# A change to a kernel

A Trainium2 kernel in raw Bass. Each change is traced through the code before it is run; then its result is given, and at the end why.

## The inputs

From the reference program:

~~~python
kernel_name = 'mk_rec_standalone_d1_rec_r8_39ba68'
~~~

The reference program's inputs, by name, type and shape:

~~~text
r_user_emb: float32 [2048, 16]
r_seq1_emb: float32 [2048, 200, 16]
r_target1_emb: float32 [2048, 16]
r_seq2_emb: float32 [2048, 200, 16]
r_target2_emb: float32 [2048, 16]
r_seq1_len: int32 [2048]
r_seq2_len: int32 [2048]
L0_rec_aW1: float32 [64, 16]
L0_rec_ab1: float32 [16]
L0_rec_aal1: float32 [16]
L0_rec_aW2: float32 [16, 8]
L0_rec_ab2: float32 [8]
L0_rec_aal2: float32 [8]
L0_rec_aW3: float32 [8, 1]
L0_rec_ab3: float32 [1]
L0_rec_mW1: float32 [80, 32]
L0_rec_mb1: float32 [32]
L0_rec_mal1: float32 [32]
L0_rec_mW2: float32 [32, 16]
L0_rec_mb2: float32 [16]
L0_rec_mal2: float32 [16]
L0_rec_mW3: float32 [16, 1]
L0_rec_mb3: float32 [1]
~~~

## The kernel

This version passes the check below. Parts that the changes do not touch are left out, as marked.

~~~python
from contextlib import ExitStack
import numpy as np
import concourse.bass as bass
from concourse import mybir
F32 = mybir.dt.float32
BF16 = mybir.dt.bfloat16
I32 = mybir.dt.int32
U16 = mybir.dt.uint16
ALU = mybir.AluOpType
ACT = mybir.ActivationFunctionType
AX_X = mybir.AxisListType.X
P = 128
B, L, D = 2048, 200, 16
AH1, AH2 = 16, 8
MH1, MH2 = 32, 16
TU = 64
NT = 2 * B // TU
NG, NU = 8, 8
# ... lines 19 to 21 left out
AJ = AH1 + AH2
PARTS = 3
NI, NA = 4, 2
NK = L // (NA * NI)
NC = 4
# ... lines 27 to 30 left out
TW, TC, TM = 3, 3, 2
RW, RC, RM = 2, 2, 3
# ... lines 33 to 36 left out
T_HEAD = [0, NT // 2 - 4, NT // 2]
HCOLS = [NU * t for t in T_HEAD]
C_G8 = 0
C_G16 = C_G8 + 8
C_G32 = C_G16 + 4
C_SEL = C_G32 + 4
C_M8 = C_SEL + 3
C_E16 = C_M8 + 64
C_ONE = C_E16 + P
C_IOTA = C_ONE + 256
C_END = C_IOTA + L
K_W16B = 0
K_W16A = K_W16B + 4 * AH1 + AH2 + 2
K_W8 = K_W16A + 2
K_W32 = K_W8 + 3
K_MW1 = K_W32 + MH2 + 2
# ... lines 53 to 56 left out
R_MW3, R_MB2, R_AL1, R_MAL2 = R_W2 + AH2, R_W2 + AH2 + 1, R_W2 + AH2 + 2, R_W2 + AH2 + 3
N16 = R_MAL2 + 1
A_2, A_M1, A_M2 = range(3)
def shape_constants():
    p = np.arange(P)
    big = np.zeros((P, C_END), np.float32)
# ... lines 63 to 72 left out
    for x in range(2):
        for part in range(PARTS):
            for y in range(2):
                hot[64 * x + PARTS * y + part, y] = 1
    hot_bits = hot.reshape(P, -1).astype(np.uint16) * np.uint16(0x3F80)
    return big, rep, hot_bits
def build(nc, tokens_t, tokens_r, targets, lens, heads, params, cbig, chot, y_out):
    bias1_dram = nc.dram_tensor("bias1_parts", (2, 2, PARTS, NT, 4 * 64), BF16).ap()
    bias2_dram = nc.dram_tensor("bias2_parts", (2, 2, PARTS, 2 * NT, 64), BF16).ap()
    mask_dram = nc.dram_tensor("mask_rows", (2, NG, NT, HC), BF16).ap()
    with ExitStack() as ctx:
        def sb(name, shape, dt=F32):
            return ctx.enter_context(nc.sbuf_tensor(name, shape, dt))
        def psum(name, shape):
            return ctx.enter_context(nc.psum_tensor(name, shape, F32))
        def sem(name):
            return ctx.enter_context(nc.semaphore(name))
        big = sb("big", [P, C_END])
        hot = sb("hot", [P, W2C], BF16)
        w16 = sb("w16", [P, N16])
        w2r = sb("w2r", [P, AH2 + 4])
        k8 = sb("k8", [P, 3])
        w32 = sb("w32", [P, MH2 + 2])
        mw1 = sb("mw1", [P, 5, MH1])
        b1r = sb("b1r", [P, AH1 + 2])
        mb_raw = sb("mb_raw", [65, MH1 + MH2])
        mb_rows = sb("mb_rows", [65, 2, P])
        lens2 = sb("lens2", [P, 4, NG], I32)
        lensf = sb("lensf", [P, 4, NG])
        tT = sb("tT", [P, NT * NU])
        UT = sb("UT", [P, 2, NT // 4, NU])
        Dall = sb("Dall", [P, 3, AJ])
        A16 = sb("A16", [AH1, AH2])
        diag_b2 = sb("diag_b2", [AH2, AH2])
        TS4 = sb("TS4", [AH1, 4, P])
        cadd = sb("cadd", [P, AH2])
        BDc = sb("BDc", [P, NG * AJ])
        cadd4 = sb("cadd4", [P, 4 * AH1])
        Cf1 = sb("Cf1", [P, 2, 256])
        C3a = sb("C3a", [P, 2, PARTS, 256], BF16)
        Cf2 = sb("Cf2", [P, 2, 2, 2, 32])
        C3b = sb("C3b", [P, 2, 2, PARTS, 64], BF16)
        beta1 = sb("beta1", [P, 1])
        W2b = sb("W2b", [P, AH2])
        BD2 = sb("BD2", [P, 32])
        al = sb("al", [P, 3])
        beta = sb("beta", [P, 3])
        is_one = sb("is_one", [P, 3])
        inv_beta = sb("inv_beta", [P, 3])
        ratio = sb("ratio", [P, 3])
        w3b = sb("w3b", [P, 1])
        W3s = sb("W3s", [P, 64])
        b3p = sb("b3p", [P, PARTS], BF16)
        b3r = sb("b3r", [P, 2])
        b3t = sb("b3t", [P, PARTS])
# ... lines 128 to 136 left out
        Mc = sb("Mc", [P, 2, 4, 2, 2 * L], BF16)
        pooled = sb("pooled", [P, NT * NU])
        X = sb("X", [P, RX, COLS])
        cb1 = sb("cb1", [P, RC, TC, 256], BF16)
        cb2 = sb("cb2", [P, RC, TC, P], BF16)
        Wt = sb("Wt", [P, 2, AJ * NU])
        Wc = sb("Wc", [P, RS, TW, AJ * NU])
        W = sb("W", [P, RW, TW, 3, 4, AH2 * NU])
        M2 = sb("M2", [P, RM, TM, HC], BF16)
# ... lines 146 to 149 left out
        junk = sb("junk", [P, NU, L])
        g1 = sb("g1", [P, 2, 256])
        h1 = sb("h1", [P, 2, 256])
        g2 = sb("g2", [P, 256])
        h2 = sb("h2", [P, 256])
        yt = sb("yt", [NG, 256])
        yo = sb("yo", [NG, 2, NT // 4, NU])
        x1 = psum("x1", [P, 2, 512])
        x2 = psum("x2", [P, 2, 512])
        sc = psum("sc", [P, 4, 512])
        big_in, hot_in, w16_in, k8_in, w32_in, mw1_in, b1_in, mb_in, lens_in, targets_in, users_in = (
            sem(n) for n in ("big_in", "hot_in", "w16_in", "k8_in", "w32_in", "mw1_in", "b1_in", "mb_in", "lens_in",
                             "targets_in", "users_in"))
        x_in = [sem(f"x_in{k}") for k in range(RX)]
# ... lines 164 to 171 stand in the diff
        first_w, bdc1_ready, c1_done = sem("first_w"), sem("bdc1_ready"), sem("c1_done")
        wt_ready, head_scaled, lin2_done, mb_ready = (
            sem(n) for n in ("wt_ready", "head_scaled", "lin2_done", "mb_ready"))
        c2_evac, c3a_ready, c3b_ready, zeroed, bd2_ready, w3_ready, mask_ready, m_ready = (
            sem(n) for n in ("c2_evac", "c3a_ready", "c3b_ready", "zeroed", "bd2_ready", "w3_ready", "mask_ready",
                             "m_ready"))
        wc_ready, l1_done, silu1_done, x2_done, silu2_done, h2_done, hm_done, sc_done, ttr_done = (
            sem(n) for n in ("wc_ready", "l1_done", "silu1_done", "x2_done", "silu2_done", "h2_done", "hm_done",
                             "sc_done", "ttr_done"))
        hid1_done, hid2_done, hid3_done, hsilu1, hsilu2, hgate1, hgate2, ytanh, y_ready = (
            sem(n) for n in ("hid1_done", "hid2_done", "hid3_done", "hsilu1", "hsilu2", "hgate1", "hgate2", "ytanh",
# ... lines 183 to 188 stand in the diff
        block = ctx.enter_context(nc.Block())
        def store_rows(queue, n, j):
            lo, hi = T_HEAD[n] // 2, T_HEAD[n + 1] // 2
            for z in range(2):
# ... lines 193 to 198 stand in the diff
                sp.dma_start(X[:, t % RX, :], tokens_t[t]).then_inc(x_in[t % RX], 16)
            def load_biases(group, part):
                k, t, ts = group % RC, group * TC, min(TC, NT - group * TC)
                for r in range(2):
                    if part == 0:
                        sp.dma_start(cb1[64 * r:64 * r + 2 * PARTS, k, 0:ts], bias1_dram[:, r, :, t:t + ts]
                                     ).then_inc(cb_in[k], 16)
                    else:
                        sp.dma_start(cb2[64 * r:64 * r + 2 * PARTS, k, 0:ts], bias2_dram[r, :, :, 2 * t:2 * t + 2 * ts]
                                     ).then_inc(cb_in[k], 16)
            def spread_weights(group, half):
                k, ts = group % RW, min(TW, NT - group * TW)
                sp.wait_ge(wc_ready, min(NT, TW * group + TW))
                for g in range(4 * half, 4 * half + 4):
                    sp.dma_start(W[16 * g:16 * g + 16, k, 0:ts, :, g % 4].rearrange("p t m n -> p (t m) n"),
                                 Wc[16 * g:16 * g + 16, group % RS, 0:ts].rearrange("p t (m n) -> p (t m) n", m=3)
                                 ).then_inc(w_in[k], 16)
            def load_masks(group):
                k, t = group % RM, group * TM
# ... lines 218 to 283 stand in the diff
                group, half = s // TW + 1, s % TW
                if 2 <= group and group * TW < NT and half < 2:
                    if half == 0:
# ... lines 287 to 328 stand in the diff
                        act.wait_ge(l1_done, 2 * s + a + 1)
                        if s >= 2:
# ... lines 331 to 336 stand in the diff
                        if t >= 2:
                            act.wait_ge(h2_done, 2 * t - 2)
                        for b in range(2):
                            nc.scalar.activation(G2[:, t % 2, b * W2C:b * W2C + W2C], x2[:, b, 0:W2C],
                                                 ACT.Silu).then_inc(silu2_done, 1)
            act.wait_ge(mb_in, 48)
            for r in range(2):
                nc.scalar.activation(mb_rows[64 * r:64 * r + 1, 0, :].rearrange("o (g h) -> o g h", h=MH1),
                                     mb_raw[64 * r:64 * r + 1, 0:MH1].unsqueeze(1).to_broadcast([1, 4, MH1]),
                                     ACT.Identity).then_inc(mb_ready, 1)
            nc.scalar.activation(mb_rows[0:1, 1, :].rearrange("o (g h) -> o g h", h=MH2),
                                 mb_raw[0:1, MH1:].unsqueeze(1).to_broadcast([1, 8, MH2]),
                                 ACT.Identity).then_inc(mb_ready, 1)
# ... lines 350 to 357 left out
            for n in range(2):
                cols = slice(HCOLS[n], HCOLS[n + 1])
                act.wait_ge(hid3_done, n + 1)
                nc.scalar.activation(yt[:, cols], hid3[n], ACT.Tanh, bias=mb3h[0:NG, 0:1],
# ... lines 362 to 366 left out
        def _(dve):
            count = [0]
            def chain(ins):
                count[0] += 1
                ins.then_inc(dve_chain, 1)
                dve.wait_ge(dve_chain, count[0])
            nc.vector.memset(cb1[:].rearrange("p k t m -> p (k t m)").bitcast(F32), 0.0).then_inc(zeroed, 1)
            nc.vector.memset(cb2[:].rearrange("p k t m -> p (k t m)").bitcast(F32), 0.0).then_inc(zeroed, 1)
            dve.wait_ge(w16_in, 16)
            nc.vector.tensor_tensor(Dall[:, 0, 0:AH1], w16[:, AH1:2 * AH1], w16[:, 2 * AH1:3 * AH1], ALU.subtract)
            nc.vector.tensor_copy(Dall[:, 1, 0:AH1], w16[:, 3 * AH1:4 * AH1])
            chain(nc.vector.tensor_tensor(Dall[:, 2, 0:AH1], w16[:, 0:AH1], w16[:, 2 * AH1:3 * AH1], ALU.add))
            nc.vector.tensor_scalar(A16[:], w16[0:AH1, R_W2:R_W2 + AH2], w16[0:AH1, R_AL1:R_AL1 + 1], None, ALU.mult)
            dve.wait_ge(big_in, 16)
            dve.wait_ge(k8_in, 16)
            nc.vector.tensor_scalar(diag_b2[:], big[0:AH2, C_E16:C_E16 + AH2], k8[0:AH2, 1:2], None,
                                    ALU.mult).then_inc(dall_ready, 1)
            for m in range(2):
                wide = [P, 2, 4, AH2]
                ins = nc.vector.tensor_tensor(
                    BDc[:, 0:NG * AH1].rearrange("p (r m g k) -> p m r g k", r=2, m=2, g=4)[:, m],
# ... lines 388 to 430 stand in the diff
                chain(nc.vector.tensor_tensor(beta[:, lo:hi], beta[:, lo:hi], is_one[:, lo:hi], ALU.add))
                chain(nc.vector.reciprocal(inv_beta[:, lo:hi], beta[:, lo:hi]))
                chain(nc.vector.tensor_tensor(ratio[:, lo:hi], al[:, lo:hi], inv_beta[:, lo:hi], ALU.mult))
            chain(nc.vector.tensor_copy(al[:, A_2:A_2 + 1], k8[:, 0:1]))
# ... lines 435 to 440 stand in the diff
                if part < PARTS - 1:
                    chain(nc.vector.tensor_tensor(b3r[:, 0:1], b3r[:, 0:1], b3p[:, part:part + 1], ALU.subtract))
            chain(nc.vector.tensor_tensor(b3t[:], big[:, C_SEL:C_SEL + PARTS], b3p[:], ALU.mult))
            chain(nc.vector.reduce_sum(b3c[:], b3t[:], AX_X))
            nc.vector.tensor_scalar(b3s[:], big[:, C_M8:C_M8 + 64], b3c[:, 0:1], None, ALU.mult).then_inc(w3_ready, 1)
            def head_parameters():
                dve.wait_ge(w32_in, 16)
                nc.vector.tensor_copy(al[:, A_M1:A_M1 + 1], w32[:, MH2 + 1:MH2 + 2])
                chain(nc.vector.tensor_copy(al[:, A_M2:A_M2 + 1], w16[:, R_MAL2:R_MAL2 + 1]))
                gate_scales(A_M1, A_M2 + 1)
                nc.vector.tensor_scalar(W2m[:], w32[:, 0:MH2], beta[:, A_M1:A_M1 + 1], None, ALU.mult)
                nc.vector.tensor_tensor(w3m[:], w16[:, R_MW3:R_MW3 + 1], beta[:, A_M2:A_M2 + 1], ALU.mult)
                nc.vector.tensor_scalar(mb3h[:], b1r[:, AH1 + 1:AH1 + 2], 0.5, None, ALU.mult).then_inc(head_scaled, 1)
            for s in range(1, NT + 2):
                t = s - 1
                if t < NT:
                    if t >= 2:
                        dve.wait_ge(hm_done, t - 1)
                    for b in range(2):
                        half = slice(b * W2C, b * W2C + W2C)
                        dve.wait_ge(silu2_done, 2 * t + b + 1)
                        nc.vector.scalar_tensor_tensor(
                            out=H2[:, t % 2, half], in0=x2[:, b, 0:W2C], scalar=ratio[:, A_2:A_2 + 1],
                            in1=G2[:, t % 2, half], op0=ALU.mult, op1=ALU.add).then_inc(h2_done, 1)
                t = s - 2
                if t >= 0:
                    dve.wait_ge(sc_done, t + 1)
                    for u in range(NU):
                        a, b, c = u // 4, u // 2 % 2, u % 2
                        last = nc.vector.tensor_tensor_reduce(
                            out=junk[:, u], in0=sc[:, 2 * c + a, b * L:b * L + L], in1=X[:, t % RX, u * L:u * L + L],
# ... lines 472 to 478 stand in the diff
                dve.wait_ge(hsilu1, n + 1)
                nc.vector.scalar_tensor_tensor(
                    out=h1[:, :, cols], in0=hid1[n], scalar=ratio[:, A_M1:A_M1 + 1],
                    in1=g1[:, :, cols], op0=ALU.mult, op1=ALU.add).then_inc(hgate1, 1)
            for n in range(2):
                cols = slice(HCOLS[n], HCOLS[n + 1])
                dve.wait_ge(hsilu2, n + 1)
                nc.vector.scalar_tensor_tensor(
                    out=h2[:, cols], in0=hid2[n], scalar=ratio[:, A_M2:A_M2 + 1],
                    in1=g2[:, cols], op0=ALU.mult, op1=ALU.add).then_inc(hgate2, 1)
            for n in range(2):
                cols = slice(HCOLS[n], HCOLS[n + 1])
                dve.wait_ge(ytanh, n + 1)
                nc.vector.tensor_scalar(
                    yo[:, :, T_HEAD[n] // 2:T_HEAD[n + 1] // 2, :].rearrange("p z t u -> p t z u"),
                    yt[:, cols].rearrange("p (t z u) -> p t z u", z=2, u=NU), 0.5, 0.5, ALU.mult,
                    ALU.add).then_inc(y_ready, 1)
        @block.gpsimd
        def _(pool):
            nc.gpsimd.memset(W[:, 1:].rearrange("p k t m g n -> p (k t m g n)"), 0.0).then_inc(zeroed, 1)
            def user_weights(t):
                group = t // TW
                if t >= 2:
                    pool.wait_ge(wc_ready, t - 1)
                if t == RS * TW:
                    pool.wait_ge(first_w, TW)
                elif group > RS:
                    pool.wait_ge(w_in[(group - RS) % RW], 16 * NG * loads_of_weights(group - RS))
                of_users = tT[:].rearrange("p (v t c) -> p t v c", v=4, c=2)[:, t].unsqueeze(1)
                wide = [P, AJ, 4, 2]
                nc.gpsimd.tensor_tensor(
                    Wt[:, t % 2, :].rearrange("p (j v c) -> p j v c", v=4, c=2), of_users.to_broadcast(wide),
                    Dall[:, 1, :].unsqueeze(2).unsqueeze(3).to_broadcast(wide), ALU.mult).then_inc(wt_ready, 1)
                pool.wait_ge(wt_ready, t + 1)
                nc.gpsimd.tensor_tensor(
                    Wc[:, group % RS, t % TW, :].rearrange("p (j u) -> p j u", u=NU), Wt[:, t % 2, :].rearrange("p (j u) -> p j u", u=NU),
                    Dall[:, 0, :].unsqueeze(2).to_broadcast([P, AJ, NU]), ALU.add).then_inc(wc_ready, 1)
            def head_weights():
                pool.wait_ge(mw1_in, 5 * 16)
                for x in range(5):
                    nc.gpsimd.tensor_tensor(
                        M1[:, x, :].rearrange("p (g h) -> p g h", g=4),
                        big[:, C_G16:C_G16 + 4].unsqueeze(2).to_broadcast([P, 4, MH1]),
                        mw1[:, x, :].unsqueeze(1).to_broadcast([P, 4, MH1]), ALU.mult).then_inc(m_ready, 1)
                pool.wait_ge(head_scaled, 1)
                nc.gpsimd.tensor_tensor(
                    M2h[:].rearrange("p (g h) -> p g h", g=4),
                    big[:, C_G32:C_G32 + 4].unsqueeze(2).to_broadcast([P, 4, MH2]),
# ... lines 527 to 548 stand in the diff
            for t in range(NT):
                pool.wait_ge(m_in[t // TM % RM], 16 * (t // TM // RM + 1))
                pool.wait_ge(h2_done, 2 * t + 2)
                if t >= 2:
                    pool.wait_ge(sc_done, t - 1)
                nc.gpsimd.tensor_tensor(Hm[:, t % 2], H2[:, t % 2], M2[:, t // TM % RM, t % TM],
                                        ALU.mult).then_inc(hm_done, 1)
                for _ in range(2):
# ... lines 557 to 563 stand in the diff
            mm = nc.tensor.matmul
            whole = dict(start=True, stop=True)
            one = big[0:1, C_ONE:C_ONE + 256]
            pe.wait_ge(dall_ready, 1)
            for m in range(3):
                mm(x1[0:AH1, 0, m * P:m * P + P], Dall[0:AH1, m, 0:AH1], big[0:AH1, C_E16:C_E16 + P], **whole)
            pe.wait_ge(b1_in, 16)
            mm(x1[0:AH1, 0, 3 * P:4 * P], b1r[0:1, 0:AH1], one[:, 0:P], **whole).then_inc(t_done, 1)
            pe.wait_ge(targets_in, 16)
            pe.wait_ge(bdc1_ready, 1)
            for v in range(4):
                last = mm(sc[:, v, 0:P], tT[:, v * P:v * P + P], BDc[:, 0:P], **whole)
            last.then_inc(c1_done, 1)
            pe.wait_ge(ts_ready, 1)
            for m in range(4):
                mm(x1[:, 1, m * AH2:m * AH2 + AH2], TS4[:, m, :], A16[:], start=True, stop=m < 3)
            mm(x1[:, 1, 3 * AH2:4 * AH2], big[0:AH2, C_ONE:C_ONE + P], diag_b2[:], start=False,
               stop=True).then_inc(small_done, 1)
            pe.wait_ge(bdc_ready, 1)
            for v in range(4):
                last = mm(x2[:, v % 2, 64 * (v // 2):64 * (v // 2) + 64], tT[:, v * P:v * P + P], BDc[:, P:], **whole)
            last.then_inc(c_done, 1)
            pe.wait_ge(hot_in, 16)
            def weights(t, r, u, lo, hi):
                return W[64 * r:64 * r + 64, t // TW % RW, t % TW, lo:hi].rearrange("p m g (k u) -> p (m g k) u",
                                                                                     u=NU)[:, :, u]
            def layer1_narrow(t, a):
                for b in range(2):
                    for m in range(2):
                        at, col = 64 * b + 32 * m, 128 * a + 64 * b + 32 * m
# ... lines 594 to 596 left out
                for c in range(2):
                    for b in range(2):
                        for m in range(2):
                            at, u = 64 * b + 32 * m, 4 * a + 2 * b + c
                            for r in range(2):
                                last = mm(x1[at:at + 32, r, c * L:c * L + L], weights(t, r, u, m, m + 1),
                                          X[64 * r:64 * r + 64, t % RX, u * L:u * L + L], start=False, stop=c == 1,
                                          skip_group_check=True)
                last.then_inc(l1_done, 1)
            def layer1_wide(t, a):
# ... lines 607 to 612 left out
                for c in range(2):
                    for b in range(2):
                        u = 4 * a + 2 * b + c
                        for r in range(2):
                            last = mm(x1[64 * b:64 * b + 64, r, c * L:c * L + L], weights(t, r, u, 0, 2),
                                      X[64 * r:64 * r + 64, t % RX, u * L:u * L + L], start=False, stop=c == 1,
                                      skip_group_check=True)
                last.then_inc(l1_done, 1)
            def linear2(t, r, b, **flags):
                for c in range(2):
                    for a in range(2):
                        q, u = 2 * c + a, 4 * a + 2 * b + c
                        last = mm(x2[32 * q:32 * q + 32, b, r * L:r * L + L], weights(t, r, u, 2, 3),
                           X[64 * r:64 * r + 64, t % RX, u * L:u * L + L], skip_group_check=True, **flags)
                return last
            def layer2_crossed(t):
                for r in range(2):
                    last = linear2(t, r, 1 - r, start=True, stop=False)
                last.then_inc(lin2_done, 1)
            def layer2(t):
# ... lines 633 to 639 left out
                for c in range(2):
                    for a in range(2):
                        q = 2 * c + a
                        for b in range(2):
                            last = mm(x2[32 * q:32 * q + 32, b, 0:W2C].rearrange("p (r l) -> p r l", r=2),
# ... lines 645 to 647 left out
                last.then_inc(x2_done, 1)
            def score(t):
# ... lines 650 to 655 left out
                for r in range(2):
                    for q in range(4):
                        last = mm(sc[64 * r:64 * r + 64, q, 0:W2C].rearrange("p (b l) -> p b l", b=2),
# ... lines 659 to 661 left out
                last.then_inc(sc_done, 1)
            def head1(n, terms):
                half = slice(T_HEAD[n] // 2, T_HEAD[n + 1] // 2)
# ... lines 665 to 669 left out
                for x in terms:
                    for r in range(2):
# ... lines 672 to 681 left out
                        last = mm(out, M1[64 * r:64 * r + 64, x, :], moving[x][64 * r:64 * r + 64], start=False,
                                  stop=x == terms[-1], skip_group_check=True)
                return last
            def head2(n):
# ... lines 686 to 689 left out
                for r in range(2):
                    last = mm(hid2[n][64 * r:64 * r + 64], M2h[:], h1[:, r, cols], start=False, stop=True,
                              skip_group_check=True)
                last.then_inc(hid2_done, 1)
# ... lines 694 to 697 left out
            counts = {}
            def count(known, turn, per_turn):
                if turn is None:
                    return known
                if (per_turn, known) not in counts:
                    counts[per_turn, known] = turn * per_turn + known
                    pe.to_reg(counts[per_turn, known])
                return counts[per_turn, known]
            def first_wait(turn):
                if turn is not None:
                    pe.wait_ge(hot_in, 16)
# ... lines 709 to 720 stand in the diff
                    t = s - 1
                    gated = count(2 * t, turn, 12)
                    first_wait(turn)
                    if t == 0:
                        pe.wait_ge(c2_evac, 2)
                    else:
                        pe.wait_ge(h2_done, gated)
                    layer2_crossed(t)
                if s < NT:
                    evacuated = count(2 * s, turn, 12)
                    first_wait(turn)
                    if s < TW:
                        wait_for_loads(s)
                        pe.wait_ge(first_w, s + 1)
                    if s >= 1:
                        pe.wait_ge(silu1_done, evacuated)
                    layer1_narrow(s, 0)
                if 1 <= s <= NT:
                    t = s - 1
                    crossed, activated = count(t + 1, turn, 6), count(2 * t + 2, turn, 12)
# ... lines 741 to 746 stand in the diff
                    count(2 * s + 1, turn, 12), count(s - 2, turn, 6), count(s - 1, turn, 6)
                if s < NT:
                    evacuated = count(2 * s + 1, turn, 12)
                    first_wait(turn)
                    pe.wait_ge(silu1_done, evacuated)
                    layer1_wide(s, 1)
                    if TW <= s + 1 < NT:
                        wait_for_loads(s + 1, turn)
                if s >= 2:
                    t = s - 2
                    pooled_before, masked = count(t, turn, 6), count(t + 1, turn, 6)
# ... lines 758 to 763 left out
                    if turn is not None and s + 1 < TW + TURN:
                        count(2 * s, turn, 12), count(2 * s + 2, turn, 12), count(s + 1, turn, 6)
                if s == NT:
                    pe.wait_ge(users_in, 16 * 16)
# ... lines 768 to 787 left out
def kernel(**inputs):
# ... lines 789 to 791 left out
    big, rep, hot = shape_constants()
    params = rep
# ... lines 794 to 807 left out
    lens = np.concatenate([a["r_seq1_len"], a["r_seq2_len"]])
    of_users = lens.reshape(NT, 2, 4, NU).transpose(3, 0, 2, 1).reshape(NU, NT * QJ)
    heads = np.zeros((2, 2, 32, 2, NT // 2, D), np.float32)
# ... lines 811 to 819 left out
    arrays = {
# ... lines 821 to 823 left out
        "lens": np.tile(np.repeat(of_users, NI, axis=0), (NC, 1)),
# ... lines 825 to 835 left out
~~~

## The check

Each version is built for the chip and then run in the instruction-level simulator with its race detector on. The run must end, and the outputs must be finite and agree with the reference within bounds. A version can fail by a data race, a semaphore race, a deadlock, NaN or inf, wrong values, a read of memory that it has not written, or a refusal by the build. The simulator fills memory that was never written with NaN and refuses most reads of bytes that still belong to an earlier tile.

## Change 1, to the kernel above

~~~diff
--- before.py
+++ after.py
@@ -164,8 +164,10 @@
         cb_in = [sem(f"cb_in{k}") for k in range(RC)]
         w_in = [sem(f"w_in{k}") for k in range(RW)]
         m_in = [sem(f"m_in{k}") for k in range(RM)]
-        bias_stored, mask_stored, y_stored = sem("bias_stored"), sem("mask_stored"), sem("y_stored")
-        dve_chain, pool_chain = sem("dve_chain"), sem("pool_chain")
+        bias1_stored, bias2_stored, mask_stored, y_stored = (
+            sem(n) for n in ("bias1_stored", "bias2_stored", "mask_stored", "y_stored"))
+        cb_first, lensf_ready = sem("cb_first"), sem("lensf_ready")
+        dve_chain = sem("dve_chain")
         dall_ready, t_done, ts_ready, small_done, dj_ready, bdc_ready, c_done = (
             sem(n) for n in ("dall_ready", "t_done", "ts_ready", "small_done", "dj_ready", "bdc_ready", "c_done"))
         w2_in = sem("w2_in")
@@ -183,6 +185,8 @@
                              "y_ready"))
         def loads_of_weights(group):
             return group // RW + (group % RW > 0)
+        def loads_of_biases(group):
+            return 64 * (group // RC + 1) - (32 if group % RC == 0 else 0)
         hid1 = [x1[:, :, 0:HCOLS[1]], x2[:, :, 0:HCOLS[2] - HCOLS[1]]]
         hid2 = [sc[:, n, 0:HCOLS[n + 1] - HCOLS[n]] for n in range(2)]
         hid3 = [sc[0:NG, 2 + n, 0:HCOLS[n + 1] - HCOLS[n]] for n in range(2)]
@@ -193,6 +197,12 @@
                 row = 2 * j + z
                 queue.dma_start(y_out[row:row + 1, 32 * lo:32 * hi].rearrange("o (t q u) -> (o q) t u", q=4, u=NU),
                                 yo[j:NG:2, z, lo:hi, :]).then_inc(y_stored, 16)
+        def masks(engine, a, b):
+            return engine.tensor_tensor(
+                Mc[:, a, :, b, :].rearrange("p g (r l) -> p g r l", r=2),
+                big[:, C_IOTA:C_IOTA + L].unsqueeze(1).unsqueeze(1).to_broadcast([P, 4, 2, L]),
+                lensf[:, 2 * a + b, :].rearrange("p (r g) -> p g r", r=2).unsqueeze(3).to_broadcast([P, 4, 2, L]),
+                ALU.is_lt)
         @block.sync
         def _(sp):
             def load_x(t):
@@ -218,66 +228,79 @@
                 sp.dma_start(M2[:, k], mask_dram[:, :, t:t + TM].rearrange("c n t m -> (c n) (t m)").unsqueeze(1)
                              .to_broadcast([16, AH2, TM * HC])).then_inc(m_in[k], 16)
             def load_users(n):
-                q, j = n // 2, n % 2
-                for tp in range(2):
-                    at = 64 * j + 16 * tp
-                    sp.dma_start(UT[32 * q + 16 * j:32 * q + 16 * j + 16, tp],
-                                 heads[at:at + 16, 0:512].rearrange("p (t c) -> p t c", c=32)[:, :, 8 * q:8 * q + 8]
-                                 ).then_inc(users_in, 16)
-            def late_parameters():
-                sp.dma_start(w32[:],
-                              params[0:32, K_W32:K_W32 + MH2 + 2].unsqueeze(0).to_broadcast([4, 32, MH2 + 2])
-                              ).then_inc(w32_in, 16)
-                for x in range(5):
+                q, j, tp = n // 4, n // 2 % 2, n % 2
+                at = 64 * j + 16 * tp
+                sp.dma_start(UT[32 * q + 16 * j:32 * q + 16 * j + 16, tp],
+                             heads[at:at + 16, 0:512].rearrange("p (t c) -> p t c", c=32)[:, :, 8 * q:8 * q + 8]
+                             ).then_inc(users_in, 16)
+            def late_parameters(n):
+                if n == 0:
+                    sp.dma_start(w32[:],
+                                 params[0:32, K_W32:K_W32 + MH2 + 2].unsqueeze(0).to_broadcast([4, 32, MH2 + 2])
+                                 ).then_inc(w32_in, 16)
+                elif n <= 5:
+                    x = n - 1
                     sp.dma_start(mw1[:, x, :],
-                                  params[16 * x:16 * x + 16, K_MW1:K_MW1 + MH1].unsqueeze(0).to_broadcast([8, 16, MH1])
-                                  ).then_inc(mw1_in, 16)
-                for r in range(2):
+                                 params[16 * x:16 * x + 16, K_MW1:K_MW1 + MH1].unsqueeze(0).to_broadcast([8, 16, MH1])
+                                 ).then_inc(mw1_in, 16)
+                elif n <= 7:
+                    r = n - 6
                     sp.dma_start(mb_raw[64 * r:64 * r + 1, 0:MH1],
-                                  params[0:32, K_W32 + MH2:K_W32 + MH2 + 1].rearrange("h o -> o h"),
-                                  allow_slow_non_contiguous=True).then_inc(mb_in, 16)
-                sp.dma_start(mb_raw[0:1, MH1:MH1 + MH2], params[0:16, R_MB2:R_MB2 + 1].rearrange("h o -> o h"),
-                              allow_slow_non_contiguous=True).then_inc(mb_in, 16)
+                                 params[0:32, K_W32 + MH2:K_W32 + MH2 + 1].rearrange("h o -> o h"),
+                                 allow_slow_non_contiguous=True).then_inc(mb_in, 16)
+                else:
+                    sp.dma_start(mb_raw[0:1, MH1:MH1 + MH2], params[0:16, R_MB2:R_MB2 + 1].rearrange("h o -> o h"),
+                                 allow_slow_non_contiguous=True).then_inc(mb_in, 16)
             sp.dma_start(w16[:],
                          params[0:16, 0:N16].unsqueeze(0).to_broadcast([8, 16, N16])).then_inc(w16_in, 16)
             sp.dma_start(tT[:], targets).then_inc(targets_in, 16)
+            for c in range(2):
+                sp.dma_start(lens2[c:P:2],
+                             lens.rearrange("(n v c i) (t g) -> n c i t v g", n=NC, c=2, i=NI, g=NG)[0, c, 0]
+                             ).then_inc(lens_in, 16)
             sp.wait_ge(big_in, 16)
             sp.wait_ge(k8_in, 16)
-            load_x(0)
-            sp.wait_ge(c3a_ready, PARTS)
+            for t in range(3):
+                load_x(t)
+            sp.wait_ge(zeroed, 3)
+            sp.wait_ge(c3a_ready, 1)
+            for r in range(2):
+                sp.dma_start(cb1[64 * r:64 * r + 2 * PARTS, 0, 0], C3a[0:2, r]).then_inc(cb_first, 16)
             for c in range(2):
                 sp.dma_start(bias1_dram[c].rearrange("r n t m -> t (r n) m"),
-                             C3a[c:P:2].rearrange("p r n m -> p (r n) m")).then_inc(bias_stored, 16)
-            sp.wait_ge(c3b_ready, PARTS)
+                             C3a[c:P:2].rearrange("p r n m -> p (r n) m")).then_inc(bias1_stored, 16)
+            sp.wait_ge(c3b_ready, 1)
             sp.dma_start(bias2_dram.rearrange("b r n t m -> t (b r n) m"),
-                         C3b[:].rearrange("p b r n m -> p (b r n) m")).then_inc(bias_stored, 16)
-            sp.wait_ge(zeroed, 3)
-            sp.wait_ge(bias_stored, 48)
-            for part in range(2):
-                load_biases(0, part)
-            load_x(1)
+                         C3b[:].rearrange("p b r n m -> p (b r n) m")).then_inc(bias2_stored, 16)
+            sp.wait_ge(bias1_stored, 32)
+            for r in range(2):
+                sp.dma_start(cb1[64 * r:64 * r + 2 * PARTS, 0, 1:TC], bias1_dram[:, r, :, 1:TC]).then_inc(cb_first, 16)
+            sp.wait_ge(bias2_stored, 16)
+            load_biases(0, 1)
             sp.wait_ge(mask_ready, 4)
             for c in range(2):
                 sp.dma_start(mask_dram[c].rearrange("n t m -> t n m")[0:8],
                              Mc[c:16:2].rearrange("p a g b m -> p (a g) (b m)")).then_inc(mask_stored, 16)
-            for half in range(2):
-                spread_weights(1, half)
+            spread_weights(1, 0)
             sp.wait_ge(mask_stored, 32)
-            load_masks(0)
-            load_x(2)
+            for group in range(2):
+                load_masks(group)
+            for t in range(3, 5):
+                load_x(t)
+            spread_weights(1, 1)
+            for part in range(2):
+                load_biases(1, part)
             for c in range(2):
                 sp.dma_start(mask_dram[c].rearrange("n t m -> t n m")[8:],
                              Mc[16 + c:P:2].rearrange("p a g b m -> p (a g) (b m)")).then_inc(mask_stored, 16)
-            for part in range(2):
-                load_biases(1, part)
             for s in range(NT):
-                if s % TM == 0 and s + TM < NT:
+                if s % TM == 0 and 2 * TM <= s + TM < NT:
                     if s + TM >= RM * TM:
                         sp.wait_ge(sc_done, s + 2 * TM - RM * TM)
                     if s + TM == 8:
                         sp.wait_ge(mask_stored, 64)
                     load_masks(s // TM + 1)
-                if s + 3 < NT:
+                if 5 <= s + 3 < NT:
                     if s + 3 >= RX:
                         sp.wait_ge(ttr_done, s + 4 - RX)
                     load_x(s + 3)
@@ -287,42 +310,36 @@
                         sp.wait_ge(x2_done, s)
                     spread_weights(group, half)
                     load_biases(group, half)
-                if s == 4:
-                    late_parameters()
-                if 8 <= s < 16:
-                    load_users(s - 8)
+                if 10 <= s < 19:
+                    late_parameters(s - 10)
+                if 24 <= s < 40:
+                    load_users(s - 24)
             for n in range(2):
                 sp.wait_ge(y_ready, n + 1)
                 store_rows(sp, n, 0)
             sp.wait_ge(y_stored, 2 * 16 * 4)
         @block.scalar
         def _(act):
+            act.dma_start(k8[:],
+                          params[0:8, K_W8:K_W8 + 3].unsqueeze(0).to_broadcast([16, 8, 3])).then_inc(k8_in, 16)
             act.dma_start(big[:], cbig).then_inc(big_in, 16)
             act.dma_start(b1r[:], params[0:1, K_B1:K_END].to_broadcast([P, AH1 + 2])).then_inc(b1_in, 16)
-            act.dma_start(k8[:],
-                          params[0:8, K_W8:K_W8 + 3].unsqueeze(0).to_broadcast([16, 8, 3])).then_inc(k8_in, 16)
             for b in range(2):
                 for m in range(2):
                     at = 64 * b + 32 * m
                     act.dma_start(w2r[at:at + 32, :], params[AH2 * m:AH2 * m + AH2, R_W2:N16].unsqueeze(0)
                                   .to_broadcast([4, AH2, AH2 + 4])).then_inc(w2_in, 16)
             act.dma_start(hot[:].bitcast(U16), chot).then_inc(hot_in, 16)
-            for c in range(2):
-                act.dma_start(lens2[c:P:2],
-                              lens.rearrange("(n v c i) (t g) -> n c i t v g", n=NC, c=2, i=NI, g=NG)[0, c, 0]
-                              ).then_inc(lens_in, 16)
             act.wait_ge(big_in, 16)
             nc.scalar.activation(warm[:], big[:, 0:1], ACT.Silu)
-            act.wait_ge(c_done, 1)
-            for b in range(2):
-                nc.scalar.activation(Cf2[:, b], x2[:, b, 0:P].rearrange("p (a r m) -> p r a m", a=2, r=2),
-                                     ACT.Identity).then_inc(c2_evac, 1)
-            for t in range(TW):
+            def first_weights(t):
                 act.wait_ge(wc_ready, t + 1)
                 for g in range(4):
                     last = nc.scalar.activation(W[:, 0, t, :, g, :], Wc[:, 0, t].rearrange("p (m n) -> p m n", m=3),
                                                 ACT.Identity, scale=big[:, C_G16 + g:C_G16 + g + 1])
                 last.then_inc(first_w, 1)
+            for t in range(2):
+                first_weights(t)
             for s in range(NT + 1):
                 for a in range(2):
                     if s < NT:
@@ -331,6 +348,8 @@
                             act.wait_ge(x2_done, s - 1)
                         nc.scalar.activation(G1[:, s % 2, a].rearrange("p (n m) -> p n m", n=2), x1[:, :, 0:W2C],
                                              ACT.Silu).then_inc(silu1_done, 1)
+                    if s == 0 and a == 0:
+                        first_weights(2)
                     if a == 0 and s >= 1:
                         t = s - 1
                         act.wait_ge(x2_done, t + 1)
@@ -388,43 +407,6 @@
                     big[:, C_G8:C_G8 + NG].rearrange("p (r g) -> p r g", r=2).unsqueeze(3).to_broadcast(wide),
                     Dall[:, 2, AH2 * m:AH2 * m + AH2].unsqueeze(1).unsqueeze(1).to_broadcast(wide), ALU.mult)
             ins.then_inc(bdc1_ready, 1)
-            dve.wait_ge(t_done, 1)
-            nc.vector.tensor_copy(TS4[:].rearrange("p m n -> p (m n)"), x1[0:AH1, 0, :]).then_inc(ts_ready, 1)
-            dve.wait_ge(b1_in, 16)
-            nc.vector.tensor_copy(cadd4[:].rearrange("p (m g k) -> p m g k", m=2, g=4),
-                                  b1r[:, 0:AH1].rearrange("p (m k) -> p m k", m=2).unsqueeze(2)
-                                  .to_broadcast([P, 2, 4, AH2]))
-            dve.wait_ge(small_done, 1)
-            nc.vector.tensor_copy(cadd[:], x1[:, 1, 3 * AH2:4 * AH2])
-            chain(nc.vector.tensor_copy(Dall[:, :, AH1:AJ], x1[:, 1, 0:3 * AH2].rearrange("p (m k) -> p m k", m=3)))
-            nc.vector.tensor_tensor(BDc[:, NG * AH1:].rearrange("p (g k) -> p g k", g=NG),
-                                    big[:, C_G8:C_G8 + NG].unsqueeze(2).to_broadcast([P, NG, AH2]),
-                                    Dall[:, 2, AH1:AJ].unsqueeze(1).to_broadcast([P, NG, AH2]),
-                                    ALU.mult).then_inc(bdc_ready, 1)
-            dve.wait_ge(c1_done, 1)
-            chain(nc.vector.tensor_tensor(Cf1[:].rearrange("p r (v m) -> p r v m", v=4),
-                                          sc[:, :, 0:P].rearrange("p v (r m) -> p r v m", r=2),
-                                          cadd4[:].unsqueeze(1).unsqueeze(1).to_broadcast([P, 2, 4, 4 * AH1]), ALU.add))
-            for part in range(PARTS):
-                chain(nc.vector.tensor_copy(C3a[:, :, part], Cf1[:]))
-                if part < PARTS - 1:
-                    chain(nc.vector.tensor_tensor(Cf1[:], Cf1[:], C3a[:, :, part], ALU.subtract))
-            dve.nop().then_inc(c3a_ready, PARTS)
-            dve.wait_ge(w2_in, 4 * 16)
-            chain(nc.vector.tensor_scalar(beta1[:], w2r[:, AH2 + 2:AH2 + 3], -1.0, 1.0, ALU.mult, ALU.add))
-            chain(nc.vector.tensor_scalar(W2b[:], w2r[:, 0:AH2], beta1[:, 0:1], None, ALU.mult))
-            nc.vector.tensor_tensor(BD2[:].rearrange("p (g k) -> p g k", g=4),
-                                    big[:, C_M8:C_M8 + 64:16].unsqueeze(2).to_broadcast([P, 4, AH2]),
-                                    W2b[:].unsqueeze(1).to_broadcast([P, 4, AH2]), ALU.mult).then_inc(bd2_ready, 1)
-            dve.wait_ge(lens_in, 32)
-            chain(nc.vector.tensor_copy(lensf[:], lens2[:]))
-            for a in range(2):
-                for b in range(2):
-                    nc.vector.tensor_tensor(
-                        Mc[:, a, :, b, :].rearrange("p g (r l) -> p g r l", r=2),
-                        big[:, C_IOTA:C_IOTA + L].unsqueeze(1).unsqueeze(1).to_broadcast([P, 4, 2, L]),
-                        lensf[:, 2 * a + b, :].rearrange("p (r g) -> p g r", r=2).unsqueeze(3)
-                        .to_broadcast([P, 4, 2, L]), ALU.is_lt).then_inc(mask_ready, 1)
             def gate_scales(lo, hi):
                 nc.vector.tensor_scalar(is_one[:, lo:hi], al[:, lo:hi], 1.0, 2.0 ** -30, ALU.is_equal, ALU.mult)
                 chain(nc.vector.tensor_scalar(beta[:, lo:hi], al[:, lo:hi], -1.0, 1.0, ALU.mult, ALU.add))
@@ -435,6 +417,58 @@
             gate_scales(A_2, A_2 + 1)
             chain(nc.vector.tensor_tensor(w3b[:], k8[:, 2:3], beta[:, A_2:A_2 + 1], ALU.mult))
             nc.vector.tensor_scalar(W3s[:], big[:, C_M8:C_M8 + 64], w3b[:, 0:1], None, ALU.mult)
+            dve.wait_ge(t_done, 1)
+            nc.vector.tensor_copy(TS4[:].rearrange("p m n -> p (m n)"), x1[0:AH1, 0, :]).then_inc(ts_ready, 1)
+            dve.wait_ge(b1_in, 16)
+            chain(nc.vector.tensor_copy(cadd4[:].rearrange("p (m g k) -> p m g k", m=2, g=4),
+                                        b1r[:, 0:AH1].rearrange("p (m k) -> p m k", m=2).unsqueeze(2)
+                                        .to_broadcast([P, 2, 4, AH2])))
+            dve.wait_ge(c1_done, 1)
+            chain(nc.vector.tensor_tensor(Cf1[:].rearrange("p r (v m) -> p r v m", v=4),
+                                          sc[:, :, 0:P].rearrange("p v (r m) -> p r v m", r=2),
+                                          cadd4[:].unsqueeze(1).unsqueeze(1).to_broadcast([P, 2, 4, 4 * AH1]), ALU.add))
+            chain(nc.vector.tensor_copy(C3a[:, :, 0], Cf1[:]))
+            chain(nc.vector.tensor_tensor(Cf1[:], Cf1[:], C3a[:, :, 0], ALU.subtract))
+            dve.wait_ge(small_done, 1)
+            nc.vector.tensor_copy(cadd[:], x1[:, 1, 3 * AH2:4 * AH2])
+            chain(nc.vector.tensor_copy(Dall[:, :, AH1:AJ], x1[:, 1, 0:3 * AH2].rearrange("p (m k) -> p m k", m=3)))
+            nc.vector.tensor_tensor(BDc[:, NG * AH1:].rearrange("p (g k) -> p g k", g=NG),
+                                    big[:, C_G8:C_G8 + NG].unsqueeze(2).to_broadcast([P, NG, AH2]),
+                                    Dall[:, 2, AH1:AJ].unsqueeze(1).to_broadcast([P, NG, AH2]),
+                                    ALU.mult).then_inc(bdc_ready, 1)
+            chain(nc.vector.tensor_copy(C3a[:, :, 1], Cf1[:]))
+            nc.vector.tensor_tensor(C3a[:, :, 2], Cf1[:], C3a[:, :, 1], ALU.subtract).then_inc(c3a_ready, 1)
+            dve.wait_ge(c_done, 1)
+            for b in range(2):
+                ins = nc.vector.tensor_tensor(
+                    Cf2[:, b].rearrange("p a r (g k) -> p (a r g) k", k=AH2),
+                    x2[:, b, 0:P].rearrange("p (n k) -> p n k", k=AH2),
+                    cadd[:].unsqueeze(1).to_broadcast([P, 16, AH2]), ALU.add)
+                ins.then_inc(c2_evac, 1)
+            dve.wait_ge(c2_evac, 2)
+            def of_c2(part):
+                return C3b[:, :, :, part].rearrange("p b r (a m) -> p b r a m", a=2)
+            rest = Cf2[:].rearrange("p b a r m -> p b r a m")
+            for b in range(2):
+                ins = nc.vector.tensor_copy(of_c2(0)[:, b], rest[:, b])
+            chain(ins)
+            for b in range(2):
+                ins = nc.vector.tensor_tensor(rest[:, b], rest[:, b], of_c2(0)[:, b], ALU.subtract)
+            chain(ins)
+            for b in range(2):
+                ins = nc.vector.tensor_copy(of_c2(1)[:, b], rest[:, b])
+            chain(ins)
+            for b in range(2):
+                ins = nc.vector.tensor_tensor(of_c2(2)[:, b], rest[:, b], of_c2(1)[:, b], ALU.subtract)
+            ins.then_inc(c3b_ready, 1)
+            dve.wait_ge(w2_in, 4 * 16)
+            chain(nc.vector.tensor_scalar(beta1[:], w2r[:, AH2 + 2:AH2 + 3], -1.0, 1.0, ALU.mult, ALU.add))
+            chain(nc.vector.tensor_scalar(W2b[:], w2r[:, 0:AH2], beta1[:, 0:1], None, ALU.mult))
+            nc.vector.tensor_tensor(BD2[:].rearrange("p (g k) -> p g k", g=4),
+                                    big[:, C_M8:C_M8 + 64:16].unsqueeze(2).to_broadcast([P, 4, AH2]),
+                                    W2b[:].unsqueeze(1).to_broadcast([P, 4, AH2]), ALU.mult).then_inc(bd2_ready, 1)
+            dve.wait_ge(lensf_ready, 1)
+            masks(nc.vector, 1, 1).then_inc(mask_ready, 1)
             chain(nc.vector.tensor_copy(b3r[:, 0:1], b1r[:, AH1:AH1 + 1]))
             for part in range(PARTS):
                 chain(nc.vector.tensor_copy(b3p[:, part:part + 1], b3r[:, 0:1]))
@@ -472,7 +506,7 @@
                             scale=1.0, scalar=0.0, op0=ALU.mult, op1=ALU.add,
                             accum_out=pooled[:, t * NU + u:t * NU + u + 1])
                     last.then_inc(ttr_done, 1)
-                if s == 12:
+                if s == 24:
                     head_parameters()
             for n in range(2):
                 cols = slice(HCOLS[n], HCOLS[n + 1])
@@ -527,22 +561,17 @@
                     W2m[:].unsqueeze(1).to_broadcast([P, 4, MH2]), ALU.mult).then_inc(m_ready, 1)
                 nc.gpsimd.tensor_tensor(M3[:], big[:, C_G8:C_G8 + NG], w3m[:].to_broadcast([P, NG]),
                                         ALU.mult).then_inc(m_ready, 1)
+            pool.wait_ge(lens_in, 32)
+            nc.gpsimd.tensor_copy(lensf[:], lens2[:]).then_inc(lensf_ready, 1)
+            pool.wait_ge(lensf_ready, 1)
+            pool.wait_ge(big_in, 16)
+            for b in range(2):
+                masks(nc.gpsimd, 0, b).then_inc(mask_ready, 1)
             pool.wait_ge(targets_in, 16)
             pool.wait_ge(bdc_ready, 1)
             for t in range(TW):
                 user_weights(t)
-            pool.wait_ge(c2_evac, 2)
-            nc.gpsimd.tensor_tensor(
-                Cf2[:].rearrange("p b r a (g k) -> p (b r a g) k", k=AH2),
-                Cf2[:].rearrange("p b r a (g k) -> p (b r a g) k", k=AH2),
-                cadd[:].unsqueeze(1).to_broadcast([P, 32, AH2]), ALU.add).then_inc(pool_chain, 1)
-            flat = Cf2[:].rearrange("p b r a m -> p b r (a m)")
-            for part in range(PARTS):
-                pool.wait_ge(pool_chain, 2 * part + 1)
-                nc.gpsimd.tensor_copy(C3b[:, :, :, part], flat).then_inc(c3b_ready, 1)
-                if part < PARTS - 1:
-                    pool.wait_ge(c3b_ready, part + 1)
-                    nc.gpsimd.tensor_tensor(flat, flat, C3b[:, :, :, part], ALU.subtract).then_inc(pool_chain, 2)
+            masks(nc.gpsimd, 1, 0).then_inc(mask_ready, 1)
             ahead = 2 * TW
             for t in range(TW, ahead):
                 user_weights(t)
@@ -557,7 +586,7 @@
                     if ahead < min(NT, t + 1 + LEAD):
                         user_weights(ahead)
                         ahead += 1
-                if t == 16:
+                if t == 28:
                     head_weights()
         @block.tensor
         def _(pe):
@@ -709,12 +738,14 @@
             def wait_for_loads(s, turn=None):
                 tokens = count(16 * (s // RX + 1), turn, 16)
                 spread = count(16 * NG * loads_of_weights(s // TW), turn, 16 * NG) if s % TW == 0 else None
-                biases = count(64 * (s // TC // RC + 1), turn, 64) if s % TC == 0 else None
+                biases = count(loads_of_biases(s // TC), turn, 64) if s % TC == 0 else None
                 first_wait(turn)
                 pe.wait_ge(x_in[s % RX], tokens)
                 if s >= TW and s % TW == 0:
                     pe.wait_ge(w_in[s // TW % RW], spread)
-                if s % TC == 0:
+                if s < 2:
+                    pe.wait_ge(cb_first, 32 * (s + 1))
+                elif s % TC == 0:
                     pe.wait_ge(cb_in[s // TC % RC], biases)
             def slot(s, turn=None):
                 if 1 <= s <= NT:
@@ -741,6 +772,7 @@
                     first_wait(turn)
                     if t == 0:
                         pe.wait_ge(bd2_ready, 1)
+                        pe.wait_ge(cb_in[0], loads_of_biases(0))
                     pe.wait_ge(lin2_done, crossed)
                     pe.wait_ge(silu1_done, activated)
                     layer2(t)
~~~

### Trace

1. Hunks in order.
- Semaphores: `bias_stored` splits in two; `cb_first` and `lensf_ready` are new; `pool_chain` goes. `loads_of_biases` and `masks` are new.
- SP prologue: `X` tiles 0..2 and then 3, 4 load early. `cb1` slot 0 fills in two pairs of DMAs on `cb_first`. Mask groups 0 and 1 load early, and late loads are spread over `s`.
- ACT: `k8` goes first, the `Cf2` evacuation leaves, and `first_weights(2)` moves behind the first Silu.
- DVE: gate scales move up; `C3a`, `Cf2`, `C3b` and one mask are done here. `head_parameters` moves to s = 24.
- Pool: `lensf`, three masks, no `C3b`; `head_weights` at t = 28.
- PE: `wait_for_loads` uses `cb_first` for s < 2, and layer2(0) waits on `cb_in[0]`.

2. Do `load_x(3)` and `load_x(4)` overwrite a live slot? `RX` is not printed. However, `tokens = count(16 * (s // RX + 1), turn, 16)` gains 16 per turn, while `count(2 * s, turn, 12)` shows a turn of six steps. One load per slot in six steps gives RX = 6, so tiles 0..4 use slots 0..4. The loop resumes at s = 2 with tile 5, and tile 6 waits for `ttr_done` 1. No overwrite.

3. Masks: RM = 3, TM = 2. Groups 0 and 1 fill slots 0 and 1. The loop then loads group 2 at s = 2 and group 3 at s = 4 behind `sc_done` 2. Rows 0..7 are stored before `wait_ge(mask_stored, 32)`; the second pair of stores is issued only after that wait, so 32 and 64 are unambiguous.

4. Who writes `Mc`? Pool three parts, DVE one, each `+1`, and SP waits for the total 4. `lensf` is written by Pool after `lens_in` 32 (both DMAs); Pool and DVE both wait `lensf_ready` 1. Pool also waits `big_in`, and DVE waited it earlier. Operands are in SBUF with three free dims. Whether Pool accepts `is_lt` with these broadcasts, the Trainium skill does not say; it is an ordinary two-input `tensor_tensor`.

5. `Cf2` layout: x2 bank b holds v = b at column 0 and v = b + 2 at 64, hence (a, r, g, k) = 2·2·4·8 = 128 columns. The new write keeps the order a, r, m; `rest` permutes to r, a, m, matching `of_c2`, whose 64 columns split as a = 2, m = 32. The sum adds `cadd` on k. The last part, previously a subtraction followed by a copy, is now rounded on output: same value. RAW is covered by `dve.wait_ge(c2_evac, 2)` and each `chain(ins)`.

6. Removed waits: `cadd` was read by Pool behind `c2_evac`; now DVE reads it after the chained `Dall` copy. The x2 read ends before `c2_evac` 2, for which PE waits before `layer2_crossed(0)`. `x1` bank 1 is read before `bdc_ready`, which PE awaits before the main loop. The `sc` read into `Cf1` is also chained before `bdc_ready`. `C3a` parts 0 and 1 are chained, part 2 carries `c3a_ready`.

7. Cycle through ACT? `first_weights(2)` follows Silu(0,0), which needs `l1_done` 1. PE needs `first_w` 1, x tile 0 and `cb_first` 32. SP issues the first pair after `zeroed` 3 and `c3a_ready` 1, before `mask_ready`. DVE needs `t_done`, `c1_done`, `small_done`, which PE gives in the same order. Even if Pool at t = 3 must wait for `first_w` 3, the chain reaches Silu(0,0) without Pool's t = 3. No cycle.

8. `cb_in[0]`: group 0 now gives 32 (part 1 only). `loads_of_biases(0)` = 64 - 32 = 32, group 2 gives 128 - 32 = 96 = 32 + 64, group 1 gives 64. Group 2's loads follow `x2_done` 3, so PE has already passed its wait for 32. Exact.

9. `cb_first`: does 32 mean the first pair? SP issues A, B into `cb1[..., 0, 0]`, each `then_inc(cb_first, 16)`. It then issues the bias1 stores, waits `bias1_stored` 32, and issues C, D into `cb1[..., 0, 1:TC]`, again `then_inc(cb_first, 16)`. PE waits `pe.wait_ge(cb_first, 32 * (s + 1))`: 32 at s = 0 and 64 at s = 1. The total 64 needs all four. The value 32 can be A + B, but also A + C, or partial counts of several.

10. Does anything place C, D after A, B or after PE's wait? The wait between them names `bias1_stored`, which A and B do not increment. SP never waits on `cb_first`, nor on any PE result of slot 0 before C. One queue is not enough: the Trainium skill's page on DMA bandwidth and descriptors says completion is not FIFO per issuing engine, and that two DMAs in flight on one semaphore can fill each other's count. PE itself may be late: `first_w` 1 needs `bdc_ready` and Pool's masks and weights, so C, D can already be in flight at the wait.

11. Are the older waits the same? `cb_in`, `w_in` and `x_in` reuse a semaphore only after `x2_done` or `ttr_done` shows that PE passed the earlier count, and `mask_stored` is gated on SP. The split of `bias_stored` removes just such an ambiguity. `cb_first` alone has an intermediate count with ungated later increments.

12. Late work: `late_parameters(0..8)` runs at s = 10..18 and DVE's `w32_in` wait is at s = 24. Sixteen `load_users` calls run at s = 24..39 and make 16·16 in total. Pool's `head_scaled` wait at t = 28 does not block DVE's s = 24. Index maps and totals hold.

13. Weighing: layouts, counts and the wait graph hold. The one fault is the wait for `cb_first` 32, which increments of four unordered DMAs can meet. If bytes of B were missing, PE would also read `cb1` too early, but the semaphore ambiguity comes first. The forecast is a semaphore race, unless the detector takes DMAs of one queue as ordered.

Verdict before the run: it fails with a semaphore race (chance of passing: 25 in 100).

### Result

The version was refused by the build.

~~~text
AssertionError: tensor_tensor on nc.gpsimd: is_lt with in0 dt.float32, in1 dt.float32 and out dt.bfloat16 has no Pool-engine datapath: with a floating-point out the Pool engine runs only pow, or add, subtract and mult on floating-point inputs (neuron-cc: NCC_IBIR766 "the Pool engine only supports pow/add/subtract/mult for float TensorTensor", or NCC_IXCG966 / NCC_IXCG083 when in0 is a 32- or 64-bit integer); use nc.vector.tensor_tensor
  line 865, in kernel: build(nc, *args, y)
  line 530, in build: @block.gpsimd
  line 569, in _: masks(nc.gpsimd, 0, b).then_inc(mask_ready, 1)
  line 201, in masks: return engine.tensor_tensor(
~~~

## Trying a fix

The build refuses a `tensor_tensor` with `is_lt` on `nc.gpsimd` with `dt.float32` inputs and a `dt.bfloat16` output: with a floating-point output, Pool's `tensor_tensor` runs only `pow`, `add`, `subtract` and `mult`, the last three on floating-point inputs. `big` and `lensf` are float32 and `Mc` is bfloat16. The traceback goes from `masks(nc.gpsimd, 0, b)`, at line 569, to the `tensor_tensor` in `masks`. The change set this off by handing three of DVE's four comparisons to Pool; `masks(nc.gpsimd, 1, 0)` has the same slip. A repair can compute all four parts on an engine that takes this `tensor_tensor`, still giving `mask_ready` 4. DVE did so before, and the message names it. The `lensf` conversion can stay on Pool, since `lensf_ready` already carries it to DVE.

~~~diff
--- before.py
+++ after.py
@@ -469,5 +469,7 @@
                                     W2b[:].unsqueeze(1).to_broadcast([P, 4, AH2]), ALU.mult).then_inc(bd2_ready, 1)
             dve.wait_ge(lensf_ready, 1)
-            masks(nc.vector, 1, 1).then_inc(mask_ready, 1)
+            for a in range(2):
+                for b in range(2):
+                    masks(nc.vector, a, b).then_inc(mask_ready, 1)
             chain(nc.vector.tensor_copy(b3r[:, 0:1], b1r[:, AH1:AH1 + 1]))
             for part in range(PARTS):
@@ -564,13 +566,8 @@
             pool.wait_ge(lens_in, 32)
             nc.gpsimd.tensor_copy(lensf[:], lens2[:]).then_inc(lensf_ready, 1)
-            pool.wait_ge(lensf_ready, 1)
-            pool.wait_ge(big_in, 16)
-            for b in range(2):
-                masks(nc.gpsimd, 0, b).then_inc(mask_ready, 1)
             pool.wait_ge(targets_in, 16)
             pool.wait_ge(bdc_ready, 1)
             for t in range(TW):
                 user_weights(t)
-            masks(nc.gpsimd, 1, 0).then_inc(mask_ready, 1)
             ahead = 2 * TW
             for t in range(TW, ahead):
~~~

The refused operation no longer reaches Pool; the four DVE comparisons have the forms that passed before the change and again total 4 on `mask_ready`. DVE reaches them without needing any later SP load, so no cycle arises. The removed Pool waits guarded only the masks. The main risk is the fault that step 10 describes: `cb_first` 32 can be met by increments of the second pair. Whether the detector reports it is roughly even. Chance of passing: 48 in 100.

The patched version failed with a semaphore race.

~~~text
SemaphoreRace: SP (I-70) increments semaphore 128:cb_first from 32 to 48 and is not ordered after PE (I-2907)'s wait for it >= 32, which can be met by SP (I-63) (incremented it to 16), SP (I-64) (incremented it to 32) and also by SP (I-64) (incremented it to 32) and this update: on hardware the wait may pass after either.
~~~

### A second try, on top of the first

The first try's fault is gone: the build accepts the masks, and the fault it hid now shows, the one steps 9 and 10 found. SP (I-63) and (I-64), the pair into `cb1[..., 0, 0]`, raise `cb_first` to 16 and 32. SP (I-70), likely the first DMA into `cb1[..., 0, 1:TC]`, raises it to 48. PE's wait for 32 at s = 0 may therefore be met by (I-64) with (I-70), without (I-63). Between the pairs SP waits only on `bias1_stored`, which the first pair does not increment. A repair must order the second pair after the PE wait or after both counted increments. An SP wait for `cb_first` 32 gives the latter, as with `mask_stored`, and needs no new semaphore. The wait for 64 counts all four, so it stays.

~~~diff
--- before.py
+++ after.py
@@ -274,4 +274,5 @@
                          C3b[:].rearrange("p b r n m -> p (b r n) m")).then_inc(bias2_stored, 16)
             sp.wait_ge(bias1_stored, 32)
+            sp.wait_ge(cb_first, 32)
             for r in range(2):
                 sp.dma_start(cb1[64 * r:64 * r + 2 * PARTS, 0, 1:TC], bias1_dram[:, r, :, 1:TC]).then_inc(cb_first, 16)
~~~

SP now issues the second pair only after both first DMAs have completed, so no later increment can stand in for one of them in PE's wait for 32. The new wait cannot lock: both DMAs are already issued and depend on nothing later. The 64 is still the total. A third fault is possible, since the run stopped at this report, but the other reused counts on printed lines are gated by a wait or wait for the total. Chance of passing: 78 in 100.

The patched version passed the check.

The pass confirms the two patches together, not either alone, and the patched version was not run on a chip. They cure both faults for the check, but give up Pool's share of the masks. "SP waits only on `bias1_stored`" is false: `sp.wait_ge(c3b_ready, 1)` stands there too. "Must order" is false: a second semaphore for the second pair would also do.

## Why change 1 failed

Legality of a `tensor_tensor` belongs to engine, operator and dtypes together; the build states that rule, so no ordering decides it. Before the change, the four masks were `nc.vector.tensor_tensor` calls, and the engine choice alone protected them. The second fault has its own rule: among DMA increments of 16 on one semaphore, one that a wait did not count is safe only when ordered after the wait or after the increments it counted. The first version had no `cb_first`.

On a chip. The build refuses this version, so no program exists and nothing reaches a chip.

The trace in hindsight. Step 4 went wrong. It asked whether Pool accepts `is_lt`, then closed with "it is an ordinary two-input `tensor_tensor`", as if legality belonged to the instruction alone. The printed code gave a warning: every other `nc.gpsimd.tensor_tensor` printed uses `ALU.mult`, `ALU.add` or `ALU.subtract`, so the comparison was new to that engine.

Steps 9 and 10 named the second fault rightly, and the run of the first try bore it out. It ranked behind a refusal that comes while building, so step 13 was wrong to call it "the one fault" and to forecast it as the result. Step 10 also gave a false reason for PE being late: `pe.wait_ge(first_w, s + 1)` stands after `wait_for_loads(s)`, so at s = 0 it does not delay the wait on `cb_first`. Steps 9 and 10 also pass over `sp.wait_ge(c3b_ready, 1)`; it stands between the pairs, but it does not order the second pair after the first. Step 11 was wrong to say that the split of `bias_stored` removes an ambiguity: the old `sp.wait_ge(bias_stored, 48)` counted all three stores, and the split keeps the new wait for 32 from becoming ambiguous.

To carry over. When a change gives Pool a `tensor_tensor`, check operator, input dtypes and output dtype together: as the message puts it, with a floating-point output Pool runs only `pow`, or `add`, `subtract` and `mult` on floating-point inputs. A build refusal can hide a race, so keep the other faults found on the list.
